# A change to a kernel

A Trainium2 kernel in raw Bass. Each change is traced through the code before it is run; then its result is given, and at the end why.

## The inputs

From the reference program:

~~~python
kernel_name = 'mk_xattn_seq_d4_seqx_r4_c09a52'
~~~

The reference program's inputs, by name, type and shape:

~~~text
x: float32 [8, 112, 256]
ctx_1024: float32 [8, 375, 256]
mask_Bx1xSxS2_ff0: float32 [8, 1, 112, 375]
L0_xattn_sa_ln_g: float32 [256]
L0_xattn_sa_ln_b: float32 [256]
L0_xattn_sa_in_w: float32 [768, 256]
L0_xattn_sa_in_b: float32 [768]
L0_xattn_sa_out_w: float32 [256, 256]
L0_xattn_sa_out_b: float32 [256]
L0_xattn_ca_q_ln_g: float32 [256]
L0_xattn_ca_q_ln_b: float32 [256]
L0_xattn_ca_kv_ln_g: float32 [256]
L0_xattn_ca_kv_ln_b: float32 [256]
L0_xattn_ca_in_w: float32 [768, 256]
L0_xattn_ca_in_b: float32 [768]
L0_xattn_ca_out_w: float32 [256, 256]
L0_xattn_ca_out_b: float32 [256]
L0_xattn_moe_ln_g: float32 [256]
L0_xattn_moe_ln_b: float32 [256]
L0_xattn_router_w: float32 [8, 256]
L0_xattn_router_b: float32 [8]
L0_xattn_e_fc1_w: float32 [8, 1024, 256]
L0_xattn_e_fc1_b: float32 [8, 1024]
L0_xattn_e_fc2_w: float32 [8, 256, 1024]
L0_xattn_e_fc2_b: float32 [8, 256]
L1_xattn_ln1a_g: float32 [256]
L1_xattn_ln1a_b: float32 [256]
L1_xattn_ln1b_g: float32 [256]
L1_xattn_ln1b_b: float32 [256]
L1_xattn_ln2a_g: float32 [256]
L1_xattn_ln2a_b: float32 [256]
L1_xattn_ln2b_g: float32 [256]
L1_xattn_ln2b_b: float32 [256]
L1_xattn_sa_qw: float32 [256, 256]
L1_xattn_sa_qb: float32 [256]
L1_xattn_sa_kw: float32 [256, 256]
L1_xattn_sa_kb: float32 [256]
L1_xattn_sa_vw: float32 [256, 256]
L1_xattn_sa_vb: float32 [256]
L1_xattn_sa_pw: float32 [256, 256]
L1_xattn_sa_pb: float32 [256]
L1_xattn_ca_qw: float32 [256, 256]
L1_xattn_ca_qb: float32 [256]
L1_xattn_ca_kw: float32 [256, 256]
L1_xattn_ca_kb: float32 [256]
L1_xattn_ca_vw: float32 [256, 256]
L1_xattn_ca_vb: float32 [256]
L1_xattn_ca_pw: float32 [256, 256]
L1_xattn_ca_pb: float32 [256]
L1_xattn_m1_w1: float32 [256, 1024]
L1_xattn_m1_b1: float32 [1024]
L1_xattn_m1_w2: float32 [1024, 256]
L1_xattn_m1_b2: float32 [256]
L1_xattn_m2_w1: float32 [256, 1024]
L1_xattn_m2_b1: float32 [1024]
L1_xattn_m2_w2: float32 [1024, 256]
L1_xattn_m2_b2: float32 [256]
L2_xattn_s1: float32 [256]
L2_xattn_wq_c: float32 [256, 16, 64]
L2_xattn_wk_c: float32 [256, 4, 64]
L2_xattn_wv_c: float32 [256, 4, 64]
L2_xattn_wo_c: float32 [1024, 256]
L2_xattn_s2: float32 [256]
L2_xattn_w1_1: float32 [256, 2048]
L2_xattn_w2_1: float32 [1024, 256]
L2_xattn_s3: float32 [256]
L2_xattn_wq_s: float32 [256, 16, 64]
L2_xattn_wk_s: float32 [256, 4, 64]
L2_xattn_wv_s: float32 [256, 4, 64]
L2_xattn_wo_s: float32 [1024, 256]
L2_xattn_s4: float32 [256]
L2_xattn_w1_2: float32 [256, 2048]
L2_xattn_w2_2: float32 [1024, 256]
L3_xattn_ln1_w: float32 [256]
L3_xattn_ln2_w: float32 [256]
L3_xattn_Wq: float32 [256, 1024]
L3_xattn_Wk: float32 [256, 256]
L3_xattn_Wv: float32 [256, 256]
L3_xattn_Wo: float32 [1024, 256]
L3_xattn_Wgate: float32 [256, 1024]
L3_xattn_Wup: float32 [256, 1024]
L3_xattn_Wdown: float32 [1024, 256]
~~~

## The kernel

This version passes the check below. Parts that the changes do not touch are left out, as marked.

~~~python
from contextlib import ExitStack
import numpy as np
import concourse.bass as bass
from concourse import mybir
F32 = mybir.dt.float32
I32 = mybir.dt.int32
ALU = mybir.AluOpType
ACT = mybir.ActivationFunctionType
AX_X = mybir.AxisListType.X
P = 128
B, S, D = 8, 112, 256
T = 375
KC, KP = 3, 125
H, HG = 16, 4
DC = D // P
E, FF = 8, 1024
FC = FF // P
HALF = B // 2 * S
NEG = -1.0e30
class Attn:
    def __init__(self, name, dh, cross, kind, eps, norm_ctx=False, mask=None, qk=None, qkv_bias=False, out_bias=None,
                 reads_ctx=False):
        self.name, self.dh, self.cross, self.kind, self.eps = name, dh, cross, kind, eps
        self.norm_ctx, self.mask, self.qk, self.qkv_bias, self.out_bias = norm_ctx, mask, qk, qkv_bias, out_bias
        self.reads_ctx = reads_ctx
        self.nk = T if cross else S
        self.kp = KP if cross else S
        self.kc = KC if cross else 1
        self.cq = H * dh // P
        self.keys_first = qk == "norm"
        self.heads = 1 if cross and not self.keys_first else HG
        self.units = 4 * self.kc if self.keys_first else H // self.heads
        self.gu = self.units // 4
        self.no = 1 if dh == 16 else 2
        self.wg = 1 if dh == 16 else 2
        self.lag = 3 if cross else 2
        self.nprobs = 4
        self.s_banks = 4 if cross else 2
        self.w_banks = [7] if cross else [7, 2]
        self.out_step = 5 if cross else 3
        if self.keys_first:
            self.lag = 2 if cross else 1
            self.w_banks = [7, 5] if cross else [7, 5, 2, 3]
            self.out_step = 3 if cross else 2
        self.dve, self.pool = {}, {}
        if dh == 16 and cross:
            self.plan = {2: ["XT"], 4: ["CT0"], 6: ["Q0"], 8: ["CT1"], 9: ["Q1"], 11: ["K0"], 12: ["K1"], 13: ["V0"], 14: ["V1"]}
            self.dve = {0: ["norm"], 2: ["cnorm"]} if norm_ctx else {0: ["norm"]}
        elif dh == 16:
            self.plan = {1: ["XT"], 2: ["Q", "K0"], 3: ["V0"]}
            self.dve = {0: ["norm"], 1: ["stats"]} if reads_ctx else {0: ["norm"]}
        elif cross:
            self.plan = {2: ["CT0"], 3: ["CT1"], 4: ["XT"], 6: ["QP0"], 7: ["QP1"], 8: ["KP0"], 9: ["KP1"],
                         10: ["V0"], 11: ["V1"], 12: ["QT0"], 13: ["QT1"], 14: ["KT0"], 15: ["KT1"]}
            if qk == "norm":
                self.plan = {0: ["XT"], 1: ["QP0"], 2: ["QP1", "CT0"], 3: ["CT1"], 4: ["KP0"], 5: ["KP1"], 6: ["V0"], 7: ["V1"],
                             9: ["QT0"], 10: ["QT1"], 11: ["KT0", "KT1"]}
                self.dve = {0: ["norm"], 3: ["qsq"], 4: ["qss"], 5: ["ksq"], 6: ["kss"], 7: ["rsq", "qsc"], 8: ["ksc"]}
            else:
                self.plan = {4: ["XT"], 6: ["QP0"], 7: ["QP1"], 8: ["CT0"], 9: ["CT1"], 10: ["KP0"], 11: ["KP1"],
                             12: ["V0"], 13: ["V1"], 14: ["QT0", "QT1"], 15: ["KT0", "KT1"]}
                self.dve = {0: ["norm"], 2: ["cnorm"],
                            11: ["kr0"], 12: ["kr1"], 13: ["kr2"], 14: ["kr3"]}
                self.pool = {8: ["qr0"], 9: ["qr1"], 10: ["qr2"], 11: ["qr3"], 12: ["qr4"], 13: ["qr5"]}
        else:
            self.plan = {0: ["XT", "QP0", "QP1"], 1: ["KP0", "V0"], 3: ["QT0", "QT1", "KT0", "KT1"]}
            self.dve = {0: ["norm"], 1: ["qsq", "qss", "ksq", "kss", "rsq", "qsc", "ksc"]}
        self.pieces = [x for s in sorted(self.plan) for x in self.plan[s]]
        self.bank_of = {x: i % len(self.w_banks) for i, x in enumerate(self.pieces)}
        self.early = [x for s in sorted(self.plan) if s < self.out_step for x in self.plan[s]]
    def in_bank(self, bank, before=None):
        end = len(self.pieces) if before is None else self.pieces.index(before)
        return sum(self.bank_of[x] == bank for x in self.pieces[:end])
class Mlp:
    def __init__(self, name, kind, eps, act, out_bias=None, experts=1):
        self.name, self.kind, self.eps, self.act, self.out_bias, self.experts = name, kind, eps, act, out_bias, experts
BLOCKS = [
# ... lines 78 to 91 left out
NROWS = 6
class Batch:
    def __init__(self, i, o):
        self.i, self.o = i, o
    def __add__(self, k):
        return Batch(self.i, self.o + k)
def parity(m):
    return (m if isinstance(m, int) else m.o) % 2
def pair(m):
    return m // 2 if isinstance(m, int) else m.i + m.o // 2
def starts():
    at = dict(w=0, w0=0, w1=0, w2=0, w3=0, turn=0, pair=0, out=0, xn=0, cn=0, unit=0, masked=0, group=0, o=0, qk=0, ctx=0, mask=0, ff=0, hh=0, wat=0, wml=0)
    rows = []
    for blk in BLOCKS:
# ... lines 106 to 131 left out
START = starts()
def columns():
    at, n = {}, 0
    def put(name, width):
        nonlocal n
        at[name] = n
        n += width
    for blk in BLOCKS:
# ... lines 140 to 163 left out
COL, NCOL = columns()
def attn_width(blk):
    return DC * blk.cq * P + 2 * DC * D + blk.cq * D
def mlp_width(blk):
    return DC * FF * (1 if blk.act == "gelu" else 2) + FC * D + (FC if blk.experts > 1 else 0)
def build(nc, x, ctx, mask, consts, rows, b2, rbias, attn_w, mlp_w, out):
    with ExitStack() as es:
        def sb(name, shape, dt=F32):
            return es.enter_context(nc.sbuf_tensor(name, shape, dt))
        def sem(name):
            return es.enter_context(nc.semaphore(name))
        X = sb("X", [S, B, D])
# ... lines 176 to 207 left out
        oT = view["oT"].rearrange("p (c s) -> p c s", s=S)
# ... lines 209 to 213 left out
        G = arena[:, 0:FC * B * S].rearrange("p (f n) -> p f n", f=FC)
# ... lines 215 to 238 left out
        ps = es.enter_context(nc.psum_tensor("ps", [P, 8, 512], F32))
        S_BANK, T_BANK, O_BANK, W_BANK = 0, 4, 6, 7
        L_BANK = 4
# ... lines 242 to 251 left out
        w_done = [sem(f"w_done{w}") for w in range(4)]
        out_full, out_done = sem("out_full"), sem("out_done")
# ... lines 254 to 271 left out
        PREV_CROSS = {}
        last = None
        for n, blk in enumerate(BLOCKS):
# ... lines 275 to 277 left out
        ATTN = [n for n, blk in enumerate(BLOCKS) if isinstance(blk, Attn)]
        MLPS = [n for n, blk in enumerate(BLOCKS) if isinstance(blk, Mlp)]
        def wat_at(n):
            return (5 * FF // 2) * (ATTN.index(n) % 2) if BLOCKS[n].dh == 16 else 0
        def attn_weights(n):
            blk, o = BLOCKS[n], wat_at(n)
            dq = blk.cq * P
            wq = wat[:, o:o + DC * dq].rearrange("p (k n) -> p k n", k=DC)
            o += DC * dq
            wk = wat[:, o:o + DC * D].rearrange("p (k n) -> p k n", k=DC)
            o += DC * D
            wv = wat[:, o:o + DC * D].rearrange("p (k n) -> p k n", k=DC)
            o += DC * D
            wo = wat[:, o:o + blk.cq * D].rearrange("p (k n) -> p k n", k=blk.cq)
            return wq, wk, wv, wo
        WH = 4 * FF + FC
        def wml_half(n):
            return MLPS.index(n) % 2 if BLOCKS[n].act == "gelu" else 0
        def mlp_weights(n, half=None):
            blk = BLOCKS[n]
            o = WH * (wml_half(n) if half is None else half)
            w1n = FF * (1 if blk.act == "gelu" else 2)
            w1 = wml[:, o:o + DC * w1n].rearrange("p (k n) -> p k n", k=DC)
            o += DC * w1n
            w2 = wml[:, o:o + FC * D].rearrange("p (f n) -> p f n", f=FC)
            return w1, w2, wml[:, o + FC * D:o + FC * D + FC]
# ... lines 304 to 320 left out
        def head_of(u):
            return 8 * (u // 8) + 2 * (u % 4) + u // 4 % 2
        def batches(eng, body):
            body(0)
            with eng.Fori(0, B // 2 - 1) as i:
                body(Batch(i, 1))
                body(Batch(i, 2))
            body(B - 1)
            body(B)
        def count(base, per, b, k=0):
            if isinstance(b, int):
                return b * per + (base + k)
            return b.i * (2 * per) + max(b.o * per + base + k, 1)
        def more(b):
            return not isinstance(b, int) or b < B - 1
        def lagged(b, s, lag, units):
            b, s = (b, s - lag) if s >= lag else (b + -1, s - lag + units)
            return None if isinstance(b, int) and not 0 <= b < B else (b, s)
        def steps(b, blk, lag):
            return range(lag if isinstance(b, int) and b == B else blk.units)
        def evacuated(blk, st, m, name):
            w = blk.bank_of[name]
            return w_done[w], count(st[f"w{w}"], blk.in_bank(w), m, blk.in_bank(w, name) + 1)
        def wait_evacuated(eng, blk, st, m, names):
            for w in range(len(blk.w_banks)):
                mine = [x for x in names if blk.bank_of[x] == w]
                if mine:
                    eng.wait_ge(*evacuated(blk, st, m, max(mine, key=blk.pieces.index)))
        def wait(eng, s, value):
            if isinstance(value, int) and value <= 0:
                return
            eng.wait_ge(s, value)
        @block.sync
        def _(sp):
            def load_attn(n):
                blk, o = BLOCKS[n], wat_at(n)
                i = ATTN.index(n)
                back = 2 if blk.dh == 16 else 1
                if i >= back:
                    sp.wait_ge(out_done, START[ATTN[i - back] + 1]["out"])
                sp.dma_start(wat[:, o:o + attn_width(blk)], attn_w[n]).then_inc(wat_loaded[i % 2], 16)
            def load_mlp(n):
                blk, half = BLOCKS[n], wml_half(n)
                i = MLPS.index(n)
                if i:
                    sp.wait_ge(out_done, START[MLPS[i - 1] + 1]["out"])
                sp.dma_start(wml[:, WH * half:WH * half + mlp_width(blk)], mlp_w[n]).then_inc(wml_loaded[half], 16)
            def load_context(n):
                blk, st = BLOCKS[n], START[n]
                np_ = len(blk.pieces)
                if PREV_CROSS.get(n) is not None:
                    sp.wait_ge(out_done, START[PREV_CROSS[n] + 1]["out"])
                def load(m, par):
                    sp.dma_start(craw[:, par], ctx[m].rearrange("(k p) d -> p k d", p=KP))\
                        .then_inc(ctx_loaded[par], 16)
                    if blk.mask == "input":
                        sp.dma_start(mask_sb[:, par], mask[m])\
                            .then_inc(mask_loaded[par], 16)
                for m in range(B):
# ... lines 380 to 383 left out
                    elif m >= 2:
                        if blk.norm_ctx:
                            sp.wait_ge(cn_ready, st["cn"] + m - 1)
                        else:
                            sp.wait_ge(w_full, st["w"] + (m - 2) * np_ + blk.pieces.index("CT1") + 1)
                        if blk.mask == "input":
                            sp.wait_ge(masked, st["masked"] + (m - 1) * blk.units)
# ... lines 391 to 402 left out
            for n, blk in enumerate(BLOCKS):
                if n == moe:
                    for e in range(2, E):
                        sp.wait_ge(out_done, START[n]["out"] + B * e)
                        sp.dma_start(wml[:, WH * (e % 2):WH * (e % 2) + mlp_width(blk)], mlp_w[n][e])\
                            .then_inc(wml_loaded[e % 2], 16)
# ... lines 409 to 412 left out
                if isinstance(blk, Attn) and (blk.cross or blk.reads_ctx):
                    load_context(n)
            sp.wait_ge(out_done, START[-1]["out"])
            sp.dma_start(out.rearrange("b s d -> s b d"), X[:, :, :]).then_inc(stored, 16)
            sp.wait_ge(stored, 16)
        NLOAD = 5 * 16
        @block.tensor
        def _(pe):
            def attention(n):
                blk, st = BLOCKS[n], START[n]
                np_, units, gu, lag = len(blk.pieces), blk.units, blk.gu, blk.lag
                wq, wk, wv, wo = attn_weights(n)
                mm = nc.tensor.matmul
                def piece(m, name, outs_before):
                    par, half = parity(m), pair(m)
                    W_BANK = blk.w_banks[blk.bank_of[name]]
                    done, value = evacuated(blk, st, m, name)
                    wait(pe, done, value - 1)
                    if outs_before is not None and blk.bank_of[name] == 0:
                        wait(pe, out_done, outs_before)
                    source = {"Q": ["XT"], "K": ["CT0", "CT1"] if blk.cross else ["XT"]}
                    source["V"] = source["K"]
                    if name[1:] != "T0" and name[1:] != "T1":
                        wait_evacuated(pe, blk, st, m, [x for x in source.get(name[0], []) if blk.bank_of[x] != blk.bank_of[name]])
                    if name == "XT":
                        pe.wait_ge(xn_ready, count(st["xn"], 1, m, 1))
                        for c in range(DC):
                            last = nc.tensor.transpose(ps[:, W_BANK, c * S:(c + 1) * S], xn[:, c * P:(c + 1) * P],
                                                       ident[0:S, 0:S])
                    elif name in ("CT0", "CT1"):
                        c = int(name[2])
                        if blk.norm_ctx:
                            pe.wait_ge(cn_ready, count(st["cn"], 1, m, 1))
                        else:
                            pe.wait_ge(ctx_loaded[par], half * 16 + (st["ctx"] * 16 + 16))
                        for q in range(KC):
                            src = cn[0:KP, q] if blk.norm_ctx else craw[:, par, q]
# ... lines 450 to 491 left out
                def scores(b, s):
                    free = masked if blk.mask else exped
                    base = st["masked"] if blk.mask else st["unit"]
                    wait(pe, free, count(base, units, b, s - blk.s_banks + 1))
                    if s == 0:
                        wait_evacuated(pe, blk, st, b, [x for x in blk.pieces if x in ("Q", "Q0", "Q1", "K0", "K1", "QT0", "QT1", "KT0", "KT1")])
                    if blk.keys_first:
                        g, q = divmod(s, blk.kc)
# ... lines 500 to 508 left out
                def turn(b, s):
                    pe.wait_ge(scaled, count(st["turn"], units, b, s + 1))
                    wait(pe, turned, count(st["turn"], units, b, s - 1))
                    buf = probs[0:S, s % blk.nprobs]
                    for i in range(blk.heads):
                        for q in range(blk.kc):
                            o = (i * blk.kc + q) * S
                            last = nc.tensor.transpose(ps[0:blk.kp, T_BANK + s % 2, o:o + S],
                                                       buf[:, i * blk.nk + q * blk.kp:i * blk.nk + (q + 1) * blk.kp],
                                                       ident[0:S, 0:S])
                    last.then_inc(transposed, 1)
                def weigh(b, g):
                    if not blk.keys_first:
                        pe.wait_ge(turned, count(st["turn"], units, b, (g + 1) * gu))
                    elif blk.kc > 1:
                        pe.wait_ge(summed, count(0, 4, b, g + 1))
# ... lines 525 to 527 left out
                    if g == blk.wg - 1:
                        wait(pe, o_done, count(st["o"], blk.no, b))
                        wait_evacuated(pe, blk, st, b, [x for x in blk.pieces if x[0] == "V"])
                    if g == 3 and blk.no == 2:
# ... lines 532 to 534 left out
                        if blk.dh == 16:
                            for i in range(HG):
                                c = g // 2
                                last = mm(ps[32 * i:32 * i + 32, O_BANK, c * S:(c + 1) * S], vz16[0:kp, par, q, head_of(g * HG + i)],
                                          pT[0:kp, g % 4, q, i], start=g % 2 == 0 and q == 0,
                                          stop=g % 2 == 1 and q == blk.kc - 1, skip_group_check=True)
                        else:
                            for z in range(2):
                                last = mm(ps[64 * z:64 * z + 64, O_BANK, 0:HG * S], vz64[0:kp, par, q, (g - 1 + z) * 64:(g + z) * 64],
                                          pT[0:kp, (g - 1 + z) % 4, q], start=q == 0, stop=q == blk.kc - 1, skip_group_check=True)
                    if blk.keys_first:
                        for z in range(2):
                            sums = psums[0:kp, g - 1 + z] if blk.kc > 1 else pT[0:kp, g - 1 + z, 0]
                            last = mm(ps[64 * z:64 * z + 64, L_BANK, 0:HG * S], ones[0:kp], sums, start=True, stop=True,
                                      skip_group_check=True)
                    last.then_inc(av_done, 1)
                def project(b, prep):
                    pe.wait_ge(o_done, count(st["o"], blk.no, b, blk.no))
                    k = sum(blk.bank_of[x] == 0 for x in blk.early) if more(prep + -1) else 0
                    wait(pe, w_done[0], count(st["w0"], blk.in_bank(0), prep, k))
                    for c in range(blk.cq):
                        last = mm(ps[0:S, W_BANK, 0:D], oT[:, c], wo[:, c], start=c == 0, stop=c == blk.cq - 1)
                    last.then_inc(out_full, 1)
                pe.wait_ge(wat_loaded[st["wat"] % 2], 16 * (st["wat"] // 2 + 1))
                for name in blk.pieces:
                    piece(0, name, None)
                def body(b):
                    for s in steps(b, blk, blk.out_step + 1):
                        if b != B:
                            scores(b, s)
                        at = lagged(b, s, lag, units)
                        if at and not blk.keys_first:
                            turn(*at)
                        at = lagged(b, s, lag + 1 - blk.keys_first, units)
                        if blk.keys_first and s == blk.out_step and b != 0:
                            project(b + -1, min(b + 1, B) if isinstance(b, int) else b + 1)
                        if at and at[1] % (gu * blk.wg) == gu * blk.wg - 1:
                            weigh(at[0], at[1] // gu)
                        if not blk.keys_first and s == blk.out_step and b != 0:
                            project(b + -1, min(b + 1, B) if isinstance(b, int) else b + 1)
# ... lines 575 to 578 left out
            def feed_forward(n):
# ... lines 580 to 590 left out
                if blk.experts > 1:
# ... lines 592 to 603 left out
                    for b in range(B):
                        if b >= 2:
                            pe.wait_ge(out_done, st["out"] + b - 1)
                        mm(ps[0:S, T_BANK + b % 2, 0:D], gT[:, b * S:(b + 1) * S], b2_sb[:, :], start=True, stop=True)\
                            .then_inc(out_full, 1)
                def expert(base_f, base_o, w1, w2, e_wait):
                    e_wait()
                    nb = 4
                    for half in range(2):
                        for f in range(FC):
# ... lines 614 to 623 left out
                            else:
                                wait(pe, f_done, base_f + (t - 1))
                                for v in range(2):
                                    for k2 in range(DC):
# ... lines 628 to 632 left out
                    for b in range(B):
                        if b % 4 == 0:
                            pe.wait_ge(f_done, base_f + FC * (b // 4 + 1))
                        if b >= 2:
                            pe.wait_ge(out_done, base_o + (b - 1))
                        else:
                            pe.wait_ge(out_done, base_o)
                        for f in range(FC):
                            last = mm(ps[0:S, T_BANK + b % 2, 0:D], G[:, f, b * S:(b + 1) * S], w2[:, f],
# ... lines 642 to 656 left out
            for n, blk in enumerate(BLOCKS):
                wait(pe, out_done, START[n]["out"])
                (attention if isinstance(blk, Attn) else feed_forward)(n)
        @block.scalar
        def _(act):
            go = nc.scalar.activation
            def attention(n):
# ... lines 664 to 666 left out
                def piece(m, name):
                    par, k = parity(m), blk.pieces.index(name)
                    if name in ("Q", "Q0", "Q1"):
                        return
                    act.wait_ge(w_full, count(st["w"], np_, m, k + 1))
                    W = ps[:, blk.w_banks[blk.bank_of[name]]]
                    if name == "XT":
                        for c in range(DC):
                            bias = cs(blk.name + "_b", DC)[:, c:c + 1] if blk.kind == "ln" else 0.0
                            last = go(hT[:, c], W[:, c * S:(c + 1) * S], ACT.Identity, bias=bias,
                                      scale=cs(blk.name + "_g", DC)[:, c:c + 1])
                    elif name in ("CT0", "CT1"):
                        c = int(name[2])
                        if blk.norm_ctx:
                            bias = cs(blk.name + "_cb", DC)[:, c:c + 1] if blk.kind == "ln" else 0.0
                            last = go(cT[:, c], W[:, 0:T], ACT.Identity, bias=bias, scale=cs(blk.name + "_cg", DC)[:, c:c + 1])
                        else:
                            last = go(cT[:, c], W[:, 0:T], ACT.Copy)
                    elif name in ("K0", "K1"):
                        for i, c in enumerate([int(name[1])] if blk.cross else range(DC)):
                            last = go(kT[:, par, c, 0:nk], W[:, i * S:i * S + nk], ACT.Identity,
                                      bias=cs(blk.name + "_bk", DC)[:, c:c + 1])
                    elif name in ("V0", "V1"):
                        chunks = ([0, 1] if name == "V0" else [2]) if blk.cross else [0]
                        for i, q in enumerate(chunks):
                            src = W[0:kp, i * D:(i + 1) * D]
                            if blk.dh == 16:
                                dst = vz[0:kp, par, q * H * 32:(q + 1) * H * 32]
                                dst = bass.AP(tensor=dst.tensor, offset=dst.offset, ap=[list(dst.ap[0]), [64, 8], [48, 2], [1, 16]])
                                last = go(dst, src.rearrange("p (a z d) -> p a z d", z=2, d=16), ACT.Copy)
                            else:
                                last = go(vz64[0:kp, par, q], src, ACT.Copy)
                    elif name in ("QP0", "QP1"):
                        i = int(name[2])
                        last = go(qt[0:S, i * 512:(i + 1) * 512], W[0:S], ACT.Copy)
                    elif name in ("KP0", "KP1"):
                        chunks = ([0, 1] if name == "KP0" else [2]) if blk.cross else [0]
                        last = go(kt[0:kp, chunks[0]:chunks[-1] + 1], W[0:kp, 0:len(chunks) * D].rearrange("p (k d) -> p k d", d=D),
                                  ACT.Copy)
                    elif name in ("QT0", "QT1"):
                        i = int(name[2])
                        for z in range(2):
                            last = go(qz[:, par, 8 * i + 4 * z:8 * i + 4 * z + 4], W[:, 0:4 * S].rearrange("p (r s) -> p r s", s=S),
                                      ACT.Identity, scale=cs("mask64", 2)[:, z:z + 1])
                    elif name in ("KT0", "KT1"):
                        c = int(name[2])
                        last = go(kT[:, par, c, 0:nk], W[:, 0:nk], ACT.Copy)
                    last.then_inc(w_done[blk.bank_of[name]], 1)
                def exps(b, s):
                    if blk.keys_first:
                        act.wait_ge(scored, count(st["unit"], units, b, s + 1))
                        g, q = divmod(s, blk.kc)
                        wait(act, av_done, count(st["group"], 2, b, g // 2 - 1))
                        go(pT[0:kp, g, q], ps[0:kp, S_BANK + s % blk.s_banks, 0:HG * S].rearrange("p (h s) -> p h s", s=S), ACT.Exp)\
                            .then_inc(exped, 1)
                        return
                    act.wait_ge(maxed, count(st["turn"], units, b, s + 1))
                    wait(act, transposed, count(st["turn"], units, b, s - blk.nprobs + 1))
                    src = ms[0:S, s % 2] if blk.mask else ps[0:S, S_BANK + s % blk.s_banks]
                    for i in range(blk.heads):
# ... lines 727 to 730 left out
                def evacuate(b, o):
                    act.wait_ge(av_done, count(st["group"], 4 // blk.wg, b, 4 if blk.no == 1 else o + 1))
                    if blk.dh == 16:
                        for c in range(DC):
                            last = go(oT[:, c], ps[:, O_BANK, c * S:(c + 1) * S], ACT.Identity,
                                      bias=cs(blk.name + "_bv", DC)[:, c:c + 1])
                    else:
                        last = go(oT[:, 4 * o:4 * o + 4], ps[:, O_BANK, 0:4 * S].rearrange("p (r s) -> p r s", s=S), ACT.Copy)
                    last.then_inc(o_done, 1)
# ... lines 740 to 806 left out
        def _(dve):
# ... lines 808 to 810 left out
                def __init__(self, base):
                    self.base, self.k = base, 0
                def __call__(self, ins):
                    self.k += 1
                    ins.then_inc(step, 1)
                    dve.wait_ge(step, self.base + self.k)
            def rsqrt(link, dst, p, n):
                a, y, t = var[0:p, 0:n], dst[0:p, 0:n], newton[0:p, 0:n]
                link(v.tensor_scalar(y.bitcast(I32), a.bitcast(I32), 1, None, ALU.logical_shift_right))
                link(v.tensor_scalar(y.bitcast(I32), y.bitcast(I32), -1.0, float(0x5F3759DF), ALU.mult, ALU.add))
                for _ in range(3):
                    link(v.tensor_tensor(t, y, y, ALU.mult))
                    link(v.scalar_tensor_tensor(t, t, -0.5, a, ALU.mult, ALU.mult))
                    link(v.scalar_tensor_tensor(y, t, 1.5, y, ALU.add, ALU.mult))
# ... lines 825 to 842 left out
            def normalise(dst, src, kind, scale, mean):
                if kind == "rms":
                    return v.tensor_scalar(dst, src, scale, None, ALU.mult)
                return v.tensor_scalar(dst, src, mean, scale, ALU.subtract, ALU.mult)
# ... lines 847 to 859 left out
            def attention(n):
# ... lines 861 to 864 left out
                def xs(m):
                    return X[:, m] if isinstance(m, int) else X[:, bass.ds(m.i * 2 + m.o, 1)].rearrange("p o d -> p (o d)")
                def extra(name, m, link):
# ... lines 868 to 874 left out
                    elif name == "norm":
                        if not isinstance(m, int) or m > 0:
                            dve.wait_ge(w_full, count(st["w"], np_, m, blk.pieces.index("XT") + 1 - np_))
                        one = slice(m, m + 1) if isinstance(m, int) else bass.ds(m.i * 2 + m.o, 1)
                        mean = mv8[0:S, one, 0:1].rearrange("p b o -> p (b o)")
                        normalise(xn[:, :], xs(m), blk.kind, rstd8[:, one], mean).then_inc(xn_ready, 1)
                    elif name == "cnorm":
                        dve.wait_ge(ctx_loaded[par], half * 16 + (st["ctx"] * 16 + 16))
                        if not isinstance(m, int) or m > 0:
                            dve.wait_ge(w_full, count(st["w"], np_, m, blk.pieces.index("CT1") + 1 - np_))
                        for q in range(KC):
                            mq = slice(KC * m + q, KC * m + q + 1) if isinstance(m, int) else bass.ds(m.i * (2 * KC) + (m.o * KC + q), 1)
                            last = normalise(cn[0:KP, q], craw[:, par, q], blk.kind, ctx_rstd[blk.kind][:, mq], ctx_mean[:, mq])
                        last.then_inc(cn_ready, 1)
                    elif name == "qsq":
                        dve.wait_ge(*evacuated(blk, st, m, "QP1"))
                        link(v.tensor_tensor(sq[0:S], qt[0:S], qt[0:S], ALU.mult))
                    elif name == "qss":
# ... lines 893 to 912 left out
                    elif name in ("kr0", "kr1", "kr2", "kr3"):
                        k4 = kt[0:KP].rearrange("p k (h d) -> p k h d", d=64)
                        s4 = sq[0:KP, 0:KC * D].rearrange("p (k h d) -> p k h d", k=KC, d=64)
                        for q in range(KC):
                            cos = cs("cosk", KC * 64, KP)[:, q * 64:(q + 1) * 64].unsqueeze(1)
                            sin = cs("sink", KC * 64, KP)[:, q * 64:(q + 1) * 64].unsqueeze(1)
                            if name == "kr0":
                                if q == 0:
                                    dve.wait_ge(*evacuated(blk, st, m, "KP1"))
                                last = v.tensor_tensor(s4[:, q, :, 0:32], k4[:, q, :, 32:64], sin[:, :, 0:32].broadcast_to([KP, 4, 32]), ALU.mult)
                            elif name == "kr1":
# ... lines 924 to 931 left out
                def piece(m, name):
                    if name not in ("Q", "Q0", "Q1"):
                        return
                    par, k = parity(m), blk.pieces.index(name)
                    dve.wait_ge(w_full, count(st["w"], np_, m, k + 1))
                    m16 = cs("mask16", 8).unsqueeze(2).broadcast_to([P, 8, S])
                    for i, c in enumerate(range(DC) if name == "Q" else [int(name[1])]):
                        W = ps[:, blk.w_banks[blk.bank_of[name]], i * S:(i + 1) * S]
                        last = v.scalar_tensor_tensor(qz[:, par, 8 * c:8 * c + 8], W.unsqueeze(1).broadcast_to([P, 8, S]),
                                                      cs(blk.name + "_bq", DC)[:, c:c + 1], m16, ALU.add, ALU.mult)
                    last.then_inc(w_done[blk.bank_of[name]], 1)
                def maxima(b, s):
                    par, half = parity(b), pair(b)
                    dve.wait_ge(scored, count(st["unit"], units, b, s + 1))
                    src = ps[0:S, S_BANK + s % blk.s_banks, 0:blk.heads * nk].rearrange("p (h k) -> p h k", k=nk)
                    if blk.mask:
                        wait(dve, exped, count(st["unit"], units, b, s - 1))
                        if blk.mask == "input":
                            if s == 0:
# ... lines 951 to 959 left out
                def reciprocals(b, s):
                    dve.wait_ge(exped, count(st["unit"], units, b, s + 1))
                    us = slice(s * blk.heads, (s + 1) * blk.heads)
                    v.reciprocal(rinv[:, us], rowsum[:, us]).then_inc(recipd, 1)
                def copy_turned(b, s):
                    dve.wait_ge(transposed, count(st["turn"], units, b, s + 1))
                    g = s // gu
                    wait(dve, av_done, count(st["group"], 4 // blk.wg, b, g - 3 if blk.wg == 1 else g // 2 - 1))
                    T_ = ps[0:kp, T_BANK + s % 2]
                    if blk.cross:
                        last = v.tensor_copy(pT[0:kp, g % 4, :, s % HG], T_[:, 0:KC * S].rearrange("p (k s) -> p k s", s=S))
                    else:
                        last = v.tensor_copy(pT[0:kp, g % 4, 0], T_[:, 0:HG * S].rearrange("p (h s) -> p h s", s=S))
                    last.then_inc(turned, 1)
                def add_chunks(b, s):
                    g, q = divmod(s, blk.kc)
                    if q == 0:
                        return
                    dve.wait_ge(exped, count(st["unit"], units, b, s + 1))
                    new = pT[0:kp, g, q].rearrange("p h s -> p (h s)")
                    if q == 1:
                        v.tensor_tensor(psums[0:kp, g], pT[0:kp, g, 0].rearrange("p h s -> p (h s)"), new, ALU.add)\
                            .then_inc(part_summed, 1)
                    else:
                        dve.wait_ge(part_summed, count(0, 4, b, g + 1))
                        v.tensor_tensor(psums[0:kp, g], psums[0:kp, g], new, ALU.add).then_inc(summed, 1)
                def divide(b, p):
                    dve.wait_ge(av_done, count(st["group"], 2, b, p + 1))
                    v.reciprocal(inverse, ps[:, L_BANK, 0:HG * S]).then_inc(inverted, 1)
                    dve.wait_ge(inverted, count(st["pair"], 2, b, p + 1))
                    v.tensor_tensor(oT[:, 4 * p:4 * p + 4], ps[:, O_BANK, 0:HG * S].rearrange("p (r s) -> p r s", s=S),
                                    inverse.rearrange("p (r s) -> p r s", s=S), ALU.mult).then_inc(o_done, 1)
                def update(b):
                    dve.wait_ge(out_full, count(st["out"], 1, b, 1))
                    W = ps[0:S, W_BANK, 0:D]
                    if blk.out_bias is not None:
                        links[0](v.tensor_tensor(xo[:, 0], W, bias_rows[0:S, blk.out_bias], ALU.add))
                        v.tensor_tensor(xs(b), xo[:, 0], xs(b), ALU.add).then_inc(out_done, 1)
                    else:
                        v.tensor_tensor(xs(b), W, xs(b), ALU.add).then_inc(out_done, 1)
                link = Links(chain[0])
                statistics(link, blk)
                start = chain[0] + link.k
                link = Links(start)
                for s in range(units):
                    for name in blk.dve.get(s, []):
                        extra(name, 0, link)
                    for name in blk.plan.get(s, []):
                        piece(0, name)
                c0 = link.k
                cu = int(blk.out_bias is not None)
                context = Links(start + B * c0 + (B - 2) * cu)
                def body(b):
# ... lines 1013 to 1016 left out
                    else:
                        link = Links(count(start + c0 - cu, c0 + cu, b))
                    links[0] = link
                    if blk.reads_ctx and b == B - 1:
                        dve.wait_ge(ctx_read, B)
                        context_statistics(context)
                        link = links[0] = Links(context.base + context.k)
                    for s in steps(b, blk, blk.out_step + 1):
                        if b != B and not blk.keys_first:
                            maxima(b, s)
                        at = lagged(b, s, 1, units)
                        if at and not blk.keys_first:
                            reciprocals(*at)
                        elif at and blk.kc > 1:
                            add_chunks(*at)
                        at = lagged(b, s, lag, units)
                        if at and not blk.keys_first:
                            copy_turned(*at)
                        elif at and at[1] % (2 * gu) == 2 * gu - 1:
                            divide(at[0], at[1] // (2 * gu))
                        if s == blk.out_step and b != 0:
                            update(b + -1)
                        if more(b):
                            for name in blk.dve.get(s, []):
                                extra(name, b + 1, link)
                            for name in blk.plan.get(s, []):
                                piece(b + 1, name)
                    if b == B:
                        chain[0] = start + B * (c0 + cu) + context.k
                batches(dve, body)
            def feed_forward(n):
                blk, st = BLOCKS[n], START[n]
                link = Links(chain[0])
                statistics(link, blk)
                for b in range(B):
                    last = normalise(xnA[:, b], X[:, b], blk.kind, rstd8[:, b:b + 1], mv8[0:S, b, 0:1])
                last.then_inc(xn_ready, 1)
                if blk.experts > 1:
                    dve.wait_ge(gate_full, 1)
                    link(v.tensor_tensor(logits, ps[0:S, T_BANK, 0:B * E].rearrange("p (b e) -> p b e", b=B),
                                         rb_row[0:S].rearrange("p (b e) -> p b e", b=B), ALU.add))
                    link(v.tensor_reduce(lmax, logits, AX_X, ALU.max))
                    v.tensor_tensor(rank, logits, lmax.unsqueeze(2).broadcast_to([S, B, E]), ALU.subtract).then_inc(gate_exp, 1)
                    dve.wait_ge(gate_exp, 2)
                    for b in range(B):
                        lj = logits[:, b].unsqueeze(1).broadcast_to([S, E, E])
# ... lines 1063 to 1075 left out
                    for b in range(B):
                        dve.wait_ge(out_full, st["out"] + b + 1)
                        v.tensor_tensor(X[:, b], ps[0:S, T_BANK + b % 2, 0:D], X[:, b], ALU.add).then_inc(out_done, 1)
                    chain[0] += link.k
                    base = chain[0]
                    with dve.Fori(0, E // 2) as i:
                        l2 = Links(i * 1 + base)
                        dve.wait_ge(out_done, i * (2 * B) + (st["out"] + B))
                        l2(v.tensor_copy(gcur, gates[:, bass.ds(2 * i, 2)]))
                        for half in range(2):
                            for b in range(B):
                                dve.wait_ge(out_full, i * (2 * B) + (st["out"] + B + half * B + b + 1))
                                v.scalar_tensor_tensor(X[:, b], ps[0:S, T_BANK + b % 2, 0:D], gcur[:, half, b:b + 1], X[:, b],
                                                       ALU.mult, ALU.add).then_inc(out_done, 1)
                    chain[0] += E // 2
                    return
                if blk.act != "gelu":
                    ba, bf = GLU_BASE[n]
                    for t in range(2 * FC):
# ... lines 1095 to 1098 left out
                        if blk.act == "swiglu":
                            v.tensor_scalar(ta[:, t % 2], g_ps, 7.0, None, ALU.min).then_inc(fu_read, 1)
                            link(v.tensor_scalar(tc[:, t % 2], u_ps, -7.0, 7.0, ALU.max, ALU.min))
                            dve.wait_ge(fu_read, bf + t + 1)
# ... lines 1103 to 1108 left out
                for b in range(B):
                    dve.wait_ge(out_full, st["out"] + b + 1)
                    W = ps[0:S, T_BANK + b % 2, 0:D]
                    if blk.out_bias is not None:
                        link(v.tensor_tensor(xo[:, b % 2], W, bias_rows[0:S, blk.out_bias], ALU.add))
                        v.tensor_tensor(X[:, b], xo[:, b % 2], X[:, b], ALU.add).then_inc(out_done, 1)
                    else:
                        v.tensor_tensor(X[:, b], W, X[:, b], ALU.add).then_inc(out_done, 1)
                chain[0] += link.k
            v.memset(var[:, :], 1.0).then_inc(step, 1)
# ... lines 1119 to 1121 left out
            for n, blk in enumerate(BLOCKS):
                wait(dve, out_done, START[n]["out"])
                (attention if isinstance(blk, Attn) else feed_forward)(n)
        @block.gpsimd
        def _(pool):
            pool.memset(ones[:, :], 1.0)
            pool.memset(vz[:, :, :], 0.0).then_inc(zeroed, 1)
            def attention(n):
# ... lines 1130 to 1133 left out
                def rotate(name, m):
# ... lines 1135 to 1137 left out
                    if k == 0:
                        pool.wait_ge(*evacuated(blk, st, m, "QP1"))
                    if k < 2:
                        d, o = slice(32 * k, 32 * k + 32), slice(32 - 32 * k, 64 - 32 * k)
# ... lines 1142 to 1156 left out
                def scale(b, s):
                    pool.wait_ge(recipd, count(st["turn"], units, b, s + 1))
                    p3 = probs[0:S, s % blk.nprobs, 0:blk.heads * nk].rearrange("p (h k) -> p h k", k=nk)
                    r3 = rinv[:, s * blk.heads:(s + 1) * blk.heads].unsqueeze(2).broadcast_to([S, blk.heads, nk])
                    pool.tensor_tensor(p3, p3, r3, ALU.mult).then_inc(scaled, 1)
# ... lines 1162 to 1164 left out
                def body(b):
                    for s in steps(b, blk, 0):
                        if more(b):
                            for name in blk.pool.get(s, []):
                                rotate(name, b + 1)
                        scale(b, s)
# ... lines 1171 to 1173 left out
            for n, blk in enumerate(BLOCKS):
                if isinstance(blk, Attn):
                    wait(pool, out_done, START[n]["out"])
                    attention(n)
def pack_columns(a):
    return a.reshape(-1, P).T
def chunked(w):
    k = w.shape[0] // P
    return w.reshape(k, P, -1).transpose(1, 0, 2).reshape(P, -1)
def kernel(**inputs):
# ... lines 1184 to 1200 left out
    for blk, pre in (("L0_sa", "sa"), ("L0_ca", "ca")):
# ... lines 1202 to 1205 left out
    def put(name, block_):
        consts[:block_.shape[0], COL[name]:COL[name] + block_.shape[1]] = block_
# ... lines 1208 to 1222 left out
    put("earlier", np.tile((np.arange(E)[None] < np.arange(E)[:, None]).astype(np.float32).reshape(1, -1), (P, 1)))
    put("rw", chunked(np.ascontiguousarray(a[L0 + "router_w"].T)))
    arrays = {
        "x": a["x"], "ctx": a["ctx_1024"], "mask": a["mask_Bx1xSxS2_ff0"].reshape(B, S, T), "consts": consts,
        "rows": np.stack([a[L0 + "sa_out_b"], a[L0 + "ca_out_b"], a[L1 + "sa_pb"], a[L1 + "m1_b2"], a[L1 + "ca_pb"], a[L1 + "m2_b2"]]),
        "b2": a[L0 + "e_fc2_b"], "rbias": np.tile(a[L0 + "router_b"], B),
    }
    def attn(name, wq, wk, wv, wo):
        arrays["wa_" + name] = np.ascontiguousarray(np.concatenate([chunked(w) for w in (wq, wk, wv, wo)], 1))
    def mlp(name, w1, w2):
        arrays["wm_" + name] = np.ascontiguousarray(np.concatenate([chunked(w1), chunked(w2)], 1))
# ... lines 1234 to 1249 left out
    for name, arr in arrays.items():
        arr = np.ascontiguousarray(arr)
        feeds["in_" + name] = arr
        ap[name] = nc.dram_tensor("in_" + name, arr.shape, mybir.dt.from_np(arr.dtype), kind="ExternalInput").ap()
    out = nc.dram_tensor("out_x", (B, S, D), F32, kind="ExternalOutput").ap()
# ... lines 1255 to 1260 left out
~~~

## The check

Each version is built for the chip and then run in the instruction-level simulator with its race detector on. The run must end, and the outputs must be finite and agree with the reference within bounds. A version can fail by a data race, a semaphore race, a deadlock, NaN or inf, wrong values, a read of memory that it has not written, or a refusal by the build. The simulator fills memory that was never written with NaN and refuses most reads of bytes that still belong to an earlier tile.

## Change 1, to the kernel above

~~~diff
--- before.py
+++ after.py
@@ -40,8 +40,9 @@
         self.out_step = 5 if cross else 3
         if self.keys_first:
             self.lag = 2 if cross else 1
-            self.w_banks = [7, 5] if cross else [7, 5, 2, 3]
+            self.w_banks = [7, 5] if cross else [7, 5, 2]
             self.out_step = 3 if cross else 2
+        self.out_bank = 7 if cross else 3
         self.dve, self.pool = {}, {}
         if dh == 16 and cross:
             self.plan = {2: ["XT"], 4: ["CT0"], 6: ["Q0"], 8: ["CT1"], 9: ["Q1"], 11: ["K0"], 12: ["K1"], 13: ["V0"], 14: ["V1"]}
@@ -53,9 +54,9 @@
             self.plan = {2: ["CT0"], 3: ["CT1"], 4: ["XT"], 6: ["QP0"], 7: ["QP1"], 8: ["KP0"], 9: ["KP1"],
                          10: ["V0"], 11: ["V1"], 12: ["QT0"], 13: ["QT1"], 14: ["KT0"], 15: ["KT1"]}
             if qk == "norm":
-                self.plan = {0: ["XT"], 1: ["QP0"], 2: ["QP1", "CT0"], 3: ["CT1"], 4: ["KP0"], 5: ["KP1"], 6: ["V0"], 7: ["V1"],
-                             9: ["QT0"], 10: ["QT1"], 11: ["KT0", "KT1"]}
-                self.dve = {0: ["norm"], 3: ["qsq"], 4: ["qss"], 5: ["ksq"], 6: ["kss"], 7: ["rsq", "qsc"], 8: ["ksc"]}
+                self.plan = {0: ["CT0", "CT1"], 1: ["XT", "KP0"], 2: ["KP1"], 3: ["QP0"], 4: ["QP1"], 5: ["V0"], 6: ["V1"],
+                             8: ["QT0"], 9: ["QT1"], 10: ["KT0"], 11: ["KT1"]}
+                self.dve = {0: ["norm"], 3: ["ksq"], 4: ["kss"], 5: ["qsq"], 6: ["qss", "rsq"], 7: ["qsc", "ksc"]}
             else:
                 self.plan = {4: ["XT"], 6: ["QP0"], 7: ["QP1"], 8: ["CT0"], 9: ["CT1"], 10: ["KP0"], 11: ["KP1"],
                              12: ["V0"], 13: ["V1"], 14: ["QT0", "QT1"], 15: ["KT0", "KT1"]}
@@ -428,7 +429,7 @@
                     W_BANK = blk.w_banks[blk.bank_of[name]]
                     done, value = evacuated(blk, st, m, name)
                     wait(pe, done, value - 1)
-                    if outs_before is not None and blk.bank_of[name] == 0:
+                    if outs_before is not None and blk.w_banks[blk.bank_of[name]] == blk.out_bank:
                         wait(pe, out_done, outs_before)
                     source = {"Q": ["XT"], "K": ["CT0", "CT1"] if blk.cross else ["XT"]}
                     source["V"] = source["K"]
@@ -550,10 +551,13 @@
                     last.then_inc(av_done, 1)
                 def project(b, prep):
                     pe.wait_ge(o_done, count(st["o"], blk.no, b, blk.no))
-                    k = sum(blk.bank_of[x] == 0 for x in blk.early) if more(prep + -1) else 0
-                    wait(pe, w_done[0], count(st["w0"], blk.in_bank(0), prep, k))
+                    if blk.out_bank in blk.w_banks:
+                        k = sum(blk.bank_of[x] == 0 for x in blk.early) if more(prep + -1) else 0
+                        wait(pe, w_done[0], count(st["w0"], blk.in_bank(0), prep, k))
+                    else:
+                        wait(pe, out_done, count(st["out"], 1, b))
                     for c in range(blk.cq):
-                        last = mm(ps[0:S, W_BANK, 0:D], oT[:, c], wo[:, c], start=c == 0, stop=c == blk.cq - 1)
+                        last = mm(ps[0:S, blk.out_bank, 0:D], oT[:, c], wo[:, c], start=c == 0, stop=c == blk.cq - 1)
                     last.then_inc(out_full, 1)
                 pe.wait_ge(wat_loaded[st["wat"] % 2], 16 * (st["wat"] // 2 + 1))
                 for name in blk.pieces:
@@ -991,7 +995,7 @@
                                     inverse.rearrange("p (r s) -> p r s", s=S), ALU.mult).then_inc(o_done, 1)
                 def update(b):
                     dve.wait_ge(out_full, count(st["out"], 1, b, 1))
-                    W = ps[0:S, W_BANK, 0:D]
+                    W = ps[0:S, blk.out_bank, 0:D]
                     if blk.out_bias is not None:
                         links[0](v.tensor_tensor(xo[:, 0], W, bias_rows[0:S, blk.out_bias], ALU.add))
                         v.tensor_tensor(xs(b), xo[:, 0], xs(b), ALU.add).then_inc(out_done, 1)
@@ -1032,8 +1036,6 @@
                         at = lagged(b, s, lag, units)
                         if at and not blk.keys_first:
                             copy_turned(*at)
-                        elif at and at[1] % (2 * gu) == 2 * gu - 1:
-                            divide(at[0], at[1] // (2 * gu))
                         if s == blk.out_step and b != 0:
                             update(b + -1)
                         if more(b):
@@ -1041,6 +1043,8 @@
                                 extra(name, b + 1, link)
                             for name in blk.plan.get(s, []):
                                 piece(b + 1, name)
+                        if at and blk.keys_first and at[1] % (2 * gu) == 2 * gu - 1:
+                            divide(at[0], at[1] // (2 * gu))
                     if b == B:
                         chain[0] = start + B * (c0 + cu) + context.k
                 batches(dve, body)
~~~

### Trace

**Step 1. The hunks, in order.**
- `w_banks` of keys-first self attention drops bank 3. A new `out_bank` is 7 for cross and 3 for self.
- Keys-first cross attention gets a new `plan` and `dve` table. This changes `bank_of`, the `w_done` order and `in_bank`.
- PE `piece`: the `out_done` wait is taken only for the piece whose bank equals `out_bank`.
- PE `project`: the `w_done[0]` wait stays if `out_bank` is in `w_banks`. Otherwise it becomes `wait(pe, out_done, count(st["out"], 1, b))`. The output matmul goes to `ps[0:S, blk.out_bank, 0:D]`.
- DVE `update` reads `blk.out_bank`.
- DVE `body`: `divide` moves behind `update`, `extra` and `piece`.

**Step 2. Bank 3 for self blocks.** Is it free? Self blocks have `s_banks = 2`, so scores use banks 0 and 1. T_BANK takes 4 and 5 (or L_BANK 4), O_BANK 6. The working banks are [7, 2] for dh 16 and [7, 5, 2] for keys-first. Bank 3 has only `project` as writer and `update` as reader. Output is `ps[0:S, 3, 0:256]`, 1 KiB, inside one 2 KiB bank, with `start=c == 0`. Placement is legal. At a block boundary `wait(pe, out_done, START[n]["out"])` holds the PE back.

**Step 3. The removed waits on bank 7 for self.** Bank 7 no longer receives output there, so `piece` needs no `out_done` wait for it, and its own `done, value - 1` wait orders reuse. The access that replaces it is the reuse of bank 3: `project` of batch k must follow `update` of batch k-1. `update` increments `out_done` once per batch, so k batches done means base + k. The integer form `b * per + (base + k)` gives exactly that.

**Step 4. The same wait inside the hardware loop.** What does `count` give for a symbolic batch? The line is `return b.i * (2 * per) + max(b.o * per + base + k, 1)`. `batches` runs `body(0)`, then `body(Batch(i, 1))` and `body(Batch(i, 2))` for i = 0, 1, 2, then `body(7)`, `body(8)`. `body` calls `project(b + -1, ...)` when `b != 0`. `Batch(i, 1) + -1` is `Batch(i, 0)`.
- With base 0: 2i + max(0·1 + 0 + 0, 1) = 2i + 1.
- Needed: the updates of batches 0 to 2i-1, that is 2i.
- `Batch(i, 2) + -1` gives 2i + 1, which is right. `project(6)` and `project(7)` ask for 6 and 7, right.

So with base 0 the first symbolic project asks for one more than it should. With base of at least 1 the `max` does nothing and the value is right.

**Step 5. Which block has base 0?** `starts()` begins with `out=0`, and `START[n]` is the value before block n, as `START[ATTN[i - back] + 1]["out"]` and the closing `START[-1]["out"]` show. The lists BLOCKS and the body of `starts` are left out. The visible evidence for the first block is the order of `rows` (`sa_out_b`, `ca_out_b`, then L1) and of the pair `("L0_sa", "sa"), ("L0_ca", "ca")`. The self block with `reads_ctx` computes context statistics through `context_statistics`, ahead of the cross block. The first block is thus taken to be L0_sa, a self block with `out_bank` 3, which is not in its `w_banks`.

**Step 6. First trip of block 0, by hand.** `body(0)` issues no `project`. In the trip i = 0, `body(Batch(0, 1))` reaches `s == blk.out_step` (2 or 3) and calls `project(Batch(0, 0), ...)`. The `o_done` wait is met by batch 0's evacuation. Next comes `out_done >= 0 + max(0, 1) = 1`. The helper `wait` skips only an `int` value of at most 0, and this one is an expression, so it is emitted.

Who can raise `out_done` from 0 to 1? In an attention block only `update`, through `.then_inc(out_done, 1)`. `update(Batch(0, 0))` first waits `out_full >= count(st["out"], 1, b, 1)` = 0 + max(1, 1) = 1. `out_full` is incremented by `last.then_inc(out_full, 1)` at the end of the very `project` that waits. Each stands before the other: a cycle of PE and DVE.

**Step 7. Did any earlier wait have this shape?** The old one used `prep`, which is `b + 1`, so its offset was 2 or 3 and the `max` was idle. `weigh` with `count(st["o"], blk.no, b)` is taken at g = `wg - 1`. For dh 16 self, lag + 1 = 3 and units = 4, so `Batch(i, 0)` appears only with units 1 to 3, and g = 0 falls on `Batch(i, 1)`, offset 1. The zero offset with no k is new in this change.

**Step 8. Cross keys-first plan.** The pieces alternate CT0(7), CT1(5), XT(7), KP0(5), KP1(7), QP0(5), QP1(7), V0(5), V1(7), QT0(5), QT1(7), KT0(5), KT1(7). KP0 needs CT0 in bank 7, covered by `wait_evacuated` on other-bank sources; CT1 is in its own bank and is covered by `value - 1`. `ksq` at 3 follows KP1 at 2, and `qsq` at 5 follows QP1 at 4. `rsq` comes after both `kss` and `qss`. The interiors of these extras are partly left out.

**Step 9. The moved `divide`.** Cross: units 12, lag 2, so the second `divide` of a batch falls at s = 1 of the next body, before `update` at s = 3. Self: it falls at s = 0, behind `norm`, and `update` is at s = 2. At s = 2 the first `divide` of the new batch follows `update`, and PE issues `project` before `weigh`. No cycle arises here.

**Step 10. Weighing.** Bank placement and the new plan hold on the printed lines. The wait in `project` asks for its own result on the first loop trip of the block whose output base is 0. That is independent of timing and comes before any output is stored. The remaining doubt is only the unseen order of BLOCKS. The forecast is a deadlock between PE (`out_done >= 1`) and DVE (`out_full >= 1`).

Verdict before the run: it deadlocks (chance of passing: 5 in 100).

### Result

The version deadlocked.

~~~text
DeadlockException: Deadlock detected!
simulate(): machine quiescent with 16 timeline(s) still parked — deadlock:
  Core 0: PE waits for DVE, DVE waits for PE.
  The program has branches, so an instruction said to be still to come may never run.
  Core 0: PE is stuck at I-380 (Matmult, kernel.py:560): out_done (Sem117) is 0 and must be >= 1. DVE I-9113 (TensorTensor, kernel.py:1001) would add 1, but comes 3 instructions after I-9109, where DVE is stuck; 91 more instructions would add to it.
  Core 0: DVE is stuck at I-9109 (TensorTensor, kernel.py:1000): out_full (Sem116) is 0 and must be >= 1. PE I-381 (Matmult, kernel.py:560) would add 1, but comes 1 instruction after I-380, where PE is stuck; 91 more instructions would add to it.
  Core 0: ACT is stuck at I-6366 (Activation, kernel.py:700): w_full (Sem111) is 11 and must be >= 12. PE I-324 (Matmult, kernel.py:441) adds 1 on each pass of its loop, and PE is stuck in that loop at I-380; 235 more instructions would add to it.
  Core 0: 
~~~

## Trying a fix

Steps 4 and 6 found this: PE I-380 parks on `out_done` at 0, needing 1, and DVE I-9109 on `out_full` likewise. The added wait can go: `project`'s `o_done` chain already follows DVE's `divide` or `copy_turned` of that batch, both issued after the previous `update`.

~~~diff
--- before.py
+++ after.py
@@ -555,6 +555,4 @@
                         k = sum(blk.bank_of[x] == 0 for x in blk.early) if more(prep + -1) else 0
                         wait(pe, w_done[0], count(st["w0"], blk.in_bank(0), prep, k))
-                    else:
-                        wait(pe, out_done, count(st["out"], 1, b))
                     for c in range(blk.cq):
                         last = mm(ps[0:S, blk.out_bank, 0:D], oT[:, c], wo[:, c], start=c == 0, stop=c == blk.cq - 1)
~~~

The cycle loses its PE edge. Bank 3 stays ordered: keys-first `o_done` comes from `divide(b, 1)`, and in the dh 16 block `weigh` waits for `turned` of unit 3; DVE issues both after `update` of batch b-1. The risk is a detector that wants a direct wait, but other places already let a later instruction's increment cover earlier reads on one engine. A second fault in the new cross plan could still appear. Chance of passing: 82 in 100.

The patched version passed the check.

The run confirms that the patched version ends without the deadlock and that no race is reported on bank 3; it was not run on a chip. The patch cures the fault and gives up only the direct `out_done` wait for self blocks. "both issued after the previous `update`" holds for `copy_turned` only from unit 2 on: in `body`, `copy_turned` of units 0 and 1 comes before `update(b + -1)`. The forecast's unit 3 is right.

## Why change 1 failed

The deciding rule is the clamp in the code: for a symbolic batch `count` never returns less than 1 on the first trip, and `wait` skips only an `int`. Before the change, the `w_done[0]` wait took its target from `prep`, whose offset kept the clamp idle.

Without the added wait, the order on bank 3 rests on the DVE queue, which the Trainium skill's PSUM page calls strict FIFO. Where `out_bias` is set, the link in `update` also makes DVE wait until its read of bank 3 has completed.

A chip would hang on the failing version too: the skill's page on debugging hangs lists unsatisfiable semaphore waits as a cause.

The trace in hindsight. The forecast was right, and step 6 decided it. Step 4's figures recount correctly: 2i + 1 asked where 2i is needed, and 6 and 7 exact in the last two projects. Step 7 is narrower than its question: `copy_turned` already has a clamped wait, for `Batch(i, 0)` with g = 3 on `wg == 1`, max(0, 1) = 1, harmless because an earlier `weigh` raises `av_done`. Step 5 rested on the left-out `BLOCKS` and the left-out body of `starts`; `out_done` standing at 0 confirms base 0. Steps 8 and 9 found no second fault, and the patched version passed with that plan and the moved `divide`. The trace did not examine whether the added wait was needed.

To carry over. When a wait is added inside a loop through a helper that clamps its target to at least 1, evaluate it at base 0 on the first symbolic trip, and check whether the increment it then asks for depends on the instruction that waits.
